# A change to a kernel

A Trainium2 kernel in raw Bass. Each change is traced through the code before it is run; then its result is given, and at the end why.

## The inputs

The reference program's inputs, by name, type and shape:

~~~text
x: float32 [4, 512, 512]
ctx_2048: float32 [4, 64, 512]
mask_BxS2_bk0: bool [4, 64]
L0_attn_Wq: float32 [2048, 512]
L0_attn_Wk: float32 [512, 512]
L0_attn_Wv: float32 [512, 512]
L0_attn_Wo: float32 [512, 2048]
L0_ffn_router_weight: float32 [8, 512]
L0_ffn_router_bias: float32 [8]
L0_ffn_gate_up_proj: float32 [8, 512, 1024]
L0_ffn_gate_up_proj_bias: float32 [8, 1024]
L0_ffn_down_proj: float32 [8, 512, 512]
L0_ffn_down_proj_bias: float32 [8, 512]
~~~

## The kernel

This version passes the check below. Parts that the changes do not touch are left out, as marked.

~~~python
from contextlib import ExitStack
import numpy as np
import concourse.bass as bass
from concourse import mybir
F32 = mybir.dt.float32
F32R = mybir.dt.float32r
U32 = mybir.dt.uint32
U8 = mybir.dt.uint8
I32 = mybir.dt.int32
BF16 = mybir.dt.bfloat16
ALU = mybir.AluOpType
ACT = mybir.ActivationFunctionType
AX = mybir.AxisListType
P = 128
B, L, D = 4, 512, 512
T = B * L
TT = T // P
# ... lines 18 to 21 left out
MEM = 64
E, I = 8, 512
# ... lines 24 to 32 left out
TILE = 256
NT = 2 * T // TILE + E - 1
REGIONS = E * T // TILE + NT
NX = NT - E
ROW = D + E
# ... lines 38 to 50 left out
def ln_stats(nc, dve, s, norms):
# ... lines 52 to 57 left out
    for pre, t, src, stats, mv, var_eps in norms:
        k = t % 2
        dve.wait_ge(s[pre + "aggr_done"], t + 1)
        nc.vector.tensor_scalar(var_eps[:, k, 0:1], mv[:, k, 1:2], EPS, None, ALU.add).then_inc(s[pre + "eps_done"], 1)
        nc.vector.tensor_scalar(var_eps[:, k, 1:2], mv[:, k, 0:1], -1.0, None, ALU.mult).then_inc(s[pre + "eps_done"], 1)
def ln_norm(nc, pool, s, pre, t, src, dst, var_eps, half, rstd):
# ... lines 64 to 67 left out
    nc.gpsimd.tensor_scalar(dst, src, var_eps[:, k, 1:2], rstd[:, k:k + 1], ALU.add, ALU.mult).then_inc(s[pre + "norm_done"], 1)
def decoder_layer(nc, x, ctx, ctx_cols, mem_mask, wqkv, wo_rows, router_cols, router_b, gu_w, gu_b, down_w, down_b,
                  cos_t, sin_t, causal_t, ident_t, iota_t, out):
    stack = ExitStack()
    with stack:
# ... lines 73 to 76 left out
        x_res = sb("x_res", [P, TT, D])
# ... lines 78 to 89 left out
        xn = [sa("xn_hi", [P, DC, T], F32R), sa("xn_lo", [P, DC, T], F32R)]
# ... lines 91 to 326 left out
        def dve_masked(dve, n, hb):
            wait(dve, s["ptrans_done"], 3 * n - 6)
            for i in (3, 2, 1, 0):
# ... lines 330 to 334 left out
                nc.vector.tensor_tensor_reduce(
                    out=probs[:, hb, P_AT[i]:P_AT[i] + (i + 1) * P], in0=S_BANK[k][:, at:at + (i + 1) * P],
                    in1=causal[:, (QB - 1 - i) * P:L], scale=-HD ** -0.5, scalar=-NEG, op0=ALU.add, op1=ALU.min,
# ... lines 338 to 371 left out
        def dve_oadd(dve, n, odd, pairs_before):
# ... lines 373 to 375 left out
            nc.vector.tensor_tensor(o_f[r:r + HD, :], O_BANK[0:HD, :], o_part, ALU.add).then_inc(s["oadd_done"], 1)
# ... lines 377 to 379 left out
        def dve_woacc(dve, m, b, t, src=WO_BANK):
            dve.wait_ge(s["wo_done"], 4 * m + t + 1)
            tile = x_res[:, b * QB + t, :]
            nc.vector.tensor_tensor(tile, src[:, :], tile, ALU.add).then_inc(s["wo_out_done"], 1)
# ... lines 384 to 427 left out
        def pool_rope(pool, m, r, mb):
# ... lines 429 to 432 left out
            nc.gpsimd.tensor_tensor(rope[0:rows, (mb + r) % 2, :], rope[0:rows, (mb + r) % 2, :], rot[0:rows, :], ALU.add).then_inc(s["rope_sum"], 1)
        def pool_norm(pool, n, hb):
            pool.wait_ge(s["recip_done"], n + 1)
            settled(pool)
            for i in (3, 2, 1, 0):
                row = probs[:, hb, P_AT[i]:P_AT[i] + (i + 1) * P]
                nc.gpsimd.tensor_scalar(row, row, row_inv[:, hb, i:i + 1], 0.0, ALU.mult, ALU.add).then_inc(s["pnorm_done"], 1)
# ... lines 440 to 479 left out
        with nc.Block() as block:
# ... lines 481 to 496 left out
            def _(pe):
                pe.wait_ge(s["ident_in"], 16)
                pe.wait_ge(s["zero_done"], 4)
                for t in range(TT):
# ... lines 501 to 515 left out
                pe.wait_ge(s["ln_lo"], TT)
# ... lines 517 to 528 left out
            def _(act):
# ... lines 530 to 533 left out
                for t in range(TT):
# ... lines 535 to 556 left out
            def _(dve):
# ... lines 558 to 564 left out
                for t in range(TT + 3):
                    if t < TT:
# ... lines 567 to 598 left out
            def _(pool):
                nc.gpsimd.memset(half[:, :], -0.5).then_inc(s["half_done"], 1)
                pool.wait_ge(s["half_done"], 1)
                for t in range(TT):
# ... lines 603 to 622 left out
        h_rows = nc.dram_tensor("h_rows", (T, ROW), F32, kind="Internal").ap()
# ... lines 624 to 629 left out
        mask_u8 = st("mask_u8", [P, B * MEM], U8)
# ... lines 631 to 647 left out
        iota = st("iota", [P, E])
        logits = st("logits", [P, 2, E])
        top = st("top", [P, TT, 8])
        top_at = st("top_at", [P, TT, 8], U32)
        top_f = st("top_f", [P, TT, 2])
        g_exp = st("g_exp", [P, TT, 2])
        g_den = st("g_den", [P, TT])
        g_w = st("g_w", [P, TT, 2])
        one_hot = st("one_hot", [P, TT, 2, E])
        pick = st("pick", [P, TT, 2, E])
        share = st("share", [P, TT, E])
        chosen = st("chosen", [P, TT, E], BF16)
        place = st("place", [P, QB, E])
        placed = st("placed", [P, QB, 2, E])
        pos = st("pos", [P, TT, 2], U32)
        pos_hi = st("pos_hi", [P, 2, 2 * QB], U32)
        pos_f = st("pos_f", [P, 2, 2 * QB])
        tok_id = st("tok_id", [P, TT])
        row_iota = st("row_iota", [P, 1])
        lane_iota = st("lane_iota", [P, P])
# ... lines 668 to 670 left out
        empty_id = st("empty_id", [P, NT, 2])
        tile_row = st("tile_row", [P, NX, 2])
        row_hot = st("row_hot", [P, 2 * NT], F32R)
        empty = st("empty", [P, 2 * NT])
        expert_row = st("expert_row", [P, 1])
        before_me = st("before_me", [P, P], BF16)
        ones = st("ones", [P, P], BF16)
        e_start = st("e_start", [P, E + 1])
        e_rows = st("e_rows", [P, E + 1])
        e_iota = st("e_iota", [P, E + 1])
        t_iota = st("t_iota", [P, NT])
        k_tile = st("k_tile", [P, E - 1])
        upto = st("upto", [P, E + 1, E + 1])
        count = st("count", [P, E + 1])
        over = st("over", [P, E + 1, E - 1])
        n_tiles = st("n_tiles", [P, E + 1])
        summed = st("summed", [P, E + 1, E + 1])
        tiles_to = st("tiles_to", [P, E + 1])
        tiles_from = st("tiles_from", [P, E + 1])
        shift = st("shift", [P, E + 1])
        passed = st("passed", [P, NX, E])
        tile_e = st("tile_e", [P, NX])
        tile_hot = st("tile_hot", [P, NT, E + 1])
        shifted = st("shifted", [P, NX, E + 1])
        tile_shift = st("tile_shift", [P, NX])
        tile_w = st("tile_w", [P, NX], I32)
        first_row = st("first_row", [P, E, 2])
        gu_raw = st("gu_raw", [P, IB, DC, 2, P])
        dn_raw = st("dn_raw", [P, IB, D])
        gu = [st("gu_hi", [P, IB, DC, 2, P], F32R), st("gu_lo", [P, IB, DC, 2, P], F32R)]
        dn = [st("dn_hi", [P, IB, D], F32R), st("dn_lo", [P, IB, D], F32R)]
        bias_raw = st("bias_raw", [P, 2, IB, 2])
        bias = st("bias", [P, 2, IB, 2])
        bias_add = st("bias_add", [P, IB, 2])
        down_raw = st("down_raw", [P, D])
        down_bias = st("down_bias", [P, D], F32R)
        expert_hot = st("expert_hot", [P, NT], F32R)
        idx = st("idx", [P, 2 * NT], U32)
        xg = st("xg", [P, 2, 2, ROW])
        xts = [st("xt_hi", [P, 2, DC, TILE], F32R), st("xt_lo", [P, 2, DC, TILE], F32R)]
        sh_mul = st("sh_mul", [P, 2, E])
        sh = st("sh", [P, 3, 2])
        gate = st("gate", [P, 2, TILE])
        up = st("up", [P, 2, TILE])
        sig = st("sig", [P, 2, TILE])
        act_st = [st("act_hi", [P, 2, TILE], F32R), st("act_lo", [P, 2, TILE], F32R)]
        y = ctx_raw
        names2 = []
# ... lines 719 to 725 stand in the diff
                   "rank_mm", "down_in", "down_hi", "down_lo", "row_done", "lane_done", "slots_mm", "slots_done", "hot_first", "hot_done", "idx_mm", "empty_done", "idx_done", "place_done", "pos_done", "h_in0", "h_in1", "h_in2", "h_in3", "share_in", "acc_in",
                   "count_mm", "table", "table_done",
                   "gu_in0", "gu_in1", "gu_in2", "gu_in3", "dn_in0", "dn_in1", "dn_in2", "dn_in3", "b_in0", "b_in1", "rows_in0", "rows_in1",
                   "gu_hi_done", "gu_lo_first", "gu_lo_done", "dn_hi_done", "dn_lo_done", "bias_add_done", "bias_done", "shm_done", "sh_done",
                   "xtr", "xt_hi_done", "xt_lo_done", "gu_mm", "gate_done", "up_done", "sig_done", "glu_done", "act_done",
                   "ah_done", "al_done", "dn_mm", "y_first", "ys_done", "y_add"]
        CONSTS = 16
        z = {name: sem("z_" + name) for name in names2}
        M_TR, M_SC, A_TR, A_OUT, H_TR, H_LOG, RANK, SLOTS = bank
        LATE_IDX = bank[5]
        IDX_AT = P
        def pe_m_trans(pe, t):
            pe.wait_ge(z["m_norm_done"], t + 1)
            wait(pe, z["mt_done"], t)
            for c in range(DC):
                last = nc.tensor.transpose(M_TR[:, c * P:(c + 1) * P], ln_t[:, t % 2, c * P:(c + 1) * P], ident[:, :])
            last.then_inc(z["mt_tr"], 1)
        def pe_m_scores(pe, t):
            if t == 0:
                pe.wait_ge(z["ctx_t_in"], 16)
            pe.wait_ge(z["mt_done"], t + 1)
            wait(pe, z["m1"], t)
            for c in range(DC):
                last = nc.tensor.matmul(M_SC[:, 0:MEM], xt[:, c, :], ctx_t[:, t // QB, c, :], start=(c == 0), stop=(c == DC - 1))
            last.then_inc(z["msc_done"], 1)
        def pe_a_trans(pe, t):
            pe.wait_ge(z["mexp_done"], t + 1)
            wait(pe, z["at_lo"], t)
            nc.tensor.transpose(A_TR[0:MEM, 0:P], m_sc[:, t % 2, :], ident[:, :]).then_inc(z["at_tr"], 1)
        def pe_read(pe, t):
            if t % QB == 0:
                pe.wait_ge(z["ctx_lo_done"], t // QB + 1)
            pe.wait_ge(z["at_lo"], t + 1)
            wait(pe, z["x_mem"], t)
            nc.tensor.matmul(A_OUT[:, :], a_st[:, :], ctx_hi[:, t // QB, :], start=True, stop=False)
            nc.tensor.matmul(A_OUT[:, :], a_st[:, :], ctx_lo[:, t // QB, :], start=False, stop=True).then_inc(z["read_done"], 1)
        def pe_h_trans(pe, t):
            pe.wait_ge(z["h_norm_done"], t + 1)
            wait(pe, z["ht_done"], t)
            for c in range(DC):
                last = nc.tensor.transpose(H_TR[:, c * P:(c + 1) * P], ln_h[:, t % H_BUFS, c * P:(c + 1) * P], ident[:, :])
            last.then_inc(z["ht_tr"], 1)
        def pe_logits(pe, t):
            if t == 0:
                pe.wait_ge(z["rw_in"], 16)
            pe.wait_ge(z["ht_done"], t + 1)
            wait(pe, z["l1"], t)
# ... lines 773 to 775 left out
        def pe_rank(pe, q):
            if q == 0:
                pe.wait_ge(z["const_done"], CONSTS - 1)
# ... lines 779 to 782 left out
            nc.tensor.matmul(to, before_me[:, :], chosen[:, t0:t0 + QB, :], start=True, stop=False)
            for t in range(t0 + QB - 1):
                n = QB if t < t0 else t0 + QB - 1 - t
                last = nc.tensor.matmul(to[:, QB - n:QB, :], ones[:, :], chosen[:, t:t + 1, :].to_broadcast([P, n, E]),
                                        start=False, stop=(t == t0 + QB - 2))
            last.then_inc(z["rank_mm"], 1)
            if q == B - 1:
                for t in range(TT):
                    last = nc.tensor.matmul(H_LOG[:, 0:E], ones[:, :], chosen[:, t, :], start=(t == 0), stop=(t == TT - 1))
# ... lines 792 to 803 left out
        def pe_idx_rest(pe):
            pe.wait_ge(z["hot_done"], 2)
            nc.tensor.matmul(LATE_IDX[:, 0:2 * NX], slots[:, :], row_hot[:, 2 * E:2 * NT], start=True, stop=True).then_inc(z["idx_mm"], 1)
# ... lines 807 to 809 left out
        def dve_first_tiles(dve):
            dve.wait_ge(z["const_done"], CONSTS - 1)
            nc.vector.tensor_tensor(tile_hot[:, 0:E, :], e_iota[:, :].unsqueeze(1).to_broadcast([P, E, E + 1]),
                                    t_iota[:, 0:E].unsqueeze(2).to_broadcast([P, E, E + 1]), ALU.is_equal).then_inc(z["hot_first"], 1)
            nc.vector.tensor_scalar(row_hot[:, 0:2 * E], first_row[:, :, :].rearrange("p e h -> p (e h)"), row_iota[:, 0:1], None,
                                    ALU.is_equal).then_inc(z["hot_first"], 1)
            nc.vector.tensor_scalar(expert_hot[:, 0:E], t_iota[:, 0:E], expert_row[:, 0:1], None, ALU.is_equal).then_inc(z["hot_first"], 1)
        def dve_idx(dve, mm, lo, hi, src):
            dve.wait_ge(z["idx_mm"], mm)
            dve.wait_ge(z["const_done"], CONSTS)
            nc.vector.scalar_tensor_tensor(out=empty[:, lo:hi], in0=src, scalar=0.0, in1=empty_id[:, :, :].rearrange("p t h -> p (t h)")[:, lo:hi],
                                           op0=ALU.is_equal, op1=ALU.mult).then_inc(z["empty_done"], 1)
            dve.wait_ge(z["empty_done"], mm)
            nc.vector.scalar_tensor_tensor(out=idx[:, lo:hi], in0=src, scalar=-1.0, in1=empty[:, lo:hi],
                                           op0=ALU.add, op1=ALU.add).then_inc(z["idx_done"], 1)
# ... lines 825 to 837 left out
            nc.scalar.activation(m_sc[:, k, :], m_sc[:, k, :], ACT.Exp, bias=m_neg[:, k, 1:2], accum_out=m_neg[:, k, 2:3]).then_inc(z["mexp_done"], 1)
        def act_at(act, t):
            act.wait_ge(z["at_tr"], t + 1)
            wait(act, z["read_done"], t)
            act_split(a_st[0:MEM, :], A_TR[0:MEM, 0:P], z["at_hi"])
        def act_ht(act, t):
            act.wait_ge(z["ht_tr"], t + 1)
            wait(act, z["log_done"], t - 1)
            nc.scalar.activation(ht[:, t % 2, :, :], H_TR[:, :].rearrange("p (c n) -> p c n", c=DC), ACT.Copy).then_inc(z["ht_done"], 1)
        def act_gate_exp(act, q):
            act.wait_ge(z["diff_done"], 2 * q + 1)
            t0 = q * QB
            nc.scalar.activation(g_exp[:, t0:t0 + QB, 1], g_exp[:, t0:t0 + QB, 0], ACT.Exp).then_inc(z["gexp_done"], 1)
        def dve_logits(dve, t):
            dve.wait_ge(z["log_done"], t + 1)
            wait(dve, z["topi_done"], t - 1)
            nc.vector.tensor_tensor(logits[:, t % 2, :], H_LOG[:, 0:E], rb[:, :], ALU.add).then_inc(z["l1"], 1)
        def dve_m_scores(dve, t):
            b, k = t // QB, t % 2
            dve.wait_ge(z["msc_done"], t + 1)
            wait(dve, z["at_tr"], t - 1)
            nc.vector.tensor_tensor_reduce(out=m_sc[:, k, :], in0=M_SC[:, 0:MEM], in1=mask_add[:, b, :], scale=M_SCALE, scalar=NEG,
                                           op0=ALU.add, op1=ALU.max, accum_out=m_neg[:, k, 0:1]).then_inc(z["m1"], 1)
        def dve_m_neg(dve, t):
            k = t % 2
            dve.wait_ge(z["m1"], t + 1)
            nc.vector.tensor_scalar(m_neg[:, k, 1:2], m_neg[:, k, 0:1], -1.0, None, ALU.mult).then_inc(z["m3"], 1)
        def dve_top(dve, t):
            dve.wait_ge(z["l1"], t + 1)
            nc.vector.max(top[:, t, :], logits[:, t % 2, :]).then_inc(z["top_done"], 1)
        def dve_top_at(dve, t):
            dve.wait_ge(z["top_done"], t + 1)
            nc.vector.max_index(top_at[:, t, :], top[:, t, :], logits[:, t % 2, :]).then_inc(z["topi_done"], 1)
        def dve_m_sum(dve, t):
            k = t % 2
            dve.wait_ge(z["mexp_done"], t + 1)
            wait(dve, z["x_mem"], t - 1)
            nc.vector.reciprocal(m_inv[:, k, 0:1], m_neg[:, k, 2:3]).then_inc(z["msum_inv"], 1)
        def dve_m_inv(dve, t):
            k = t % 2
            dve.wait_ge(z["msum_inv"], t + 1)
            nc.vector.tensor_tensor(m_inv[:, k, 1:2], m_inv[:, k, 0:1], valid[:, t // QB:t // QB + 1], ALU.mult).then_inc(z["m_inv_done"], 1)
        def dve_q_diff(dve, q):
            t0, t1 = q * QB, q * QB + QB
            dve.wait_ge(z["topi_done"], t1)
            nc.vector.tensor_tensor(g_exp[:, t0:t1, 0], top[:, t0:t1, 1], top[:, t0:t1, 0], ALU.subtract).then_inc(z["diff_done"], 1)
            nc.vector.tensor_copy(top_f[:, t0:t1, :], top_at[:, t0:t1, 0:2]).then_inc(z["diff_done"], 1)
        def dve_q_hot(dve, q):
            t0, t1 = q * QB, q * QB + QB
            if q == 0:
                dve.wait_ge(z["small_in"], 48)
            dve.wait_ge(z["diff_done"], 2 * q + 2)
            nc.vector.tensor_tensor(one_hot[:, t0:t1, :, :].rearrange("p t j e -> p (t j) e"),
                                    top_f[:, t0:t1, :].rearrange("p t j -> p (t j)").unsqueeze(2).to_broadcast([P, 2 * QB, E]),
                                    iota[:, :].unsqueeze(1).to_broadcast([P, 2 * QB, E]), ALU.is_equal).then_inc(z["gate_step"], 1)
            dve.wait_ge(z["gexp_done"], q + 1)
            nc.vector.tensor_scalar(g_den[:, t0:t1], g_exp[:, t0:t1, 1], 1.0, None, ALU.add).then_inc(z["gate_step"], 1)
            dve.wait_ge(z["gate_step"], 5 * q + 1)
            nc.vector.tensor_tensor(chosen[:, t0:t1, :], one_hot[:, t0:t1, 0, :], one_hot[:, t0:t1, 1, :], ALU.add).then_inc(z["sel_done"], 1)
            dve.wait_ge(z["gate_step"], 5 * q + 2)
            nc.vector.reciprocal(g_w[:, t0:t1, 0], g_den[:, t0:t1]).then_inc(z["gate_step"], 1)
        def dve_q_share(dve, q):
            t0, t1 = q * QB, q * QB + QB
            dve.wait_ge(z["gate_step"], 5 * q + 3)
            nc.vector.tensor_tensor(g_w[:, t0:t1, 1], g_w[:, t0:t1, 0], g_exp[:, t0:t1, 1], ALU.mult).then_inc(z["gate_step"], 1)
            dve.wait_ge(z["gate_step"], 5 * q + 4)
            nc.vector.tensor_tensor(pick[:, t0:t1, :, :].rearrange("p t j e -> p (t j) e"),
                                    one_hot[:, t0:t1, :, :].rearrange("p t j e -> p (t j) e"),
                                    g_w[:, t0:t1, :].rearrange("p t j -> p (t j)").unsqueeze(2).to_broadcast([P, 2 * QB, E]), ALU.mult).then_inc(z["gate_step"], 1)
            dve.wait_ge(z["gate_step"], 5 * q + 5)
            nc.vector.tensor_tensor(share[:, t0:t1, :], pick[:, t0:t1, 0, :], pick[:, t0:t1, 1, :], ALU.add).then_inc(z["share_done"], 1)
        def dve_q_place(dve, q):
            t0, t1 = q * QB, q * QB + QB
            dve.wait_ge(z["rank_mm"], q + 1)
            nc.vector.tensor_tensor(place[:, :, :], RANK[:, 0:QB * E].rearrange("p (t e) -> p t e", t=QB),
                                    e_start[:, 0:E].unsqueeze(1).to_broadcast([P, QB, E]), ALU.add).then_inc(z["place_done"], 1)
            dve.wait_ge(z["place_done"], 3 * q + 1)
            for j in range(2):
                last = nc.vector.tensor_tensor(placed[:, :, j, :], one_hot[:, t0:t1, j, :], place[:, :, :], ALU.mult)
                last.then_inc(z["place_done"], 1)
            dve.wait_ge(z["place_done"], 3 * q + 3)
            with nc.allow_low_precision(reason="whole numbers below 2**15, summed in float32"):
                nc.vector.reduce_sum(pos[:, t0:t1, :].rearrange("p t j -> p (t j)"), placed[:, :, :, :].rearrange("p t j e -> p (t j) e"),
                                     AX.X).then_inc(z["pos_done"], 1)
        def dve_q_rows(dve, q):
            here = pos[:, q * QB:(q + 1) * QB, :].rearrange("p t j -> p (t j)")
            dve.wait_ge(z["pos_done"], 4 * q + 1)
            nc.vector.tensor_scalar(pos_hi[:, 0, :], here, 7, None, ALU.logical_shift_right).then_inc(z["pos_done"], 1)
            nc.vector.tensor_scalar(pos_hi[:, 1, :], here, P - 1, None, ALU.bitwise_and).then_inc(z["pos_done"], 1)
            dve.wait_ge(z["pos_done"], 4 * q + 3)
            wait(dve, z["lane_done"], 2 * QB * q)
            nc.vector.tensor_copy(pos_f[:, :, :], pos_hi[:, :, :]).then_inc(z["pos_done"], 1)
            dve.wait_ge(z["pos_done"], 4 * q + 4)
            wait(dve, z["slots_mm"], q)
            nc.vector.tensor_tensor(at_row[:, :, :], lane_iota[:, :].unsqueeze(1).to_broadcast([P, 2 * QB, P]),
                                    pos_f[:, 0, :].unsqueeze(2).to_broadcast([P, 2 * QB, P]), ALU.is_equal).then_inc(z["row_done"], 1)
        def pool_q_lanes(pool, q):
            pool.wait_ge(z["pos_done"], 4 * q + 4)
            wait(pool, z["slots_mm"], q)
            for n in range(2 * QB):
                t = q * QB + n // 2
                nc.gpsimd.tensor_scalar(at_lane[:, n, :], lane_iota[:, :], pos_f[:, 1, n:n + 1], tok_id[:, t:t + 1],
                                        ALU.is_equal, ALU.mult).then_inc(z["lane_done"], 1)
        def dve_q_lanes(dve, q):
            for n in range(2 * QB):
                t = q * QB + n // 2
                nc.vector.tensor_scalar(at_lane[:, n, :], lane_iota[:, :], pos_f[:, 1, n:n + 1], tok_id[:, t:t + 1],
                                        ALU.is_equal, ALU.mult).then_inc(z["lane_done"], 1)
        def dve_table(dve):
# ... lines 947 to 954 left out
            then(nc.vector.tensor_tensor(over[:, :, :], count[:, :].unsqueeze(2).to_broadcast([P, E1, X]),
                                         k_tile[:, :].unsqueeze(1).to_broadcast([P, E1, X]), ALU.is_gt))
# ... lines 957 to 961 left out
            then(nc.vector.tensor_tensor(passed[:, :, :], tiles_to[:, 0:E].unsqueeze(1).to_broadcast([P, NX, E]),
                                         t_iota[:, 0:NX].unsqueeze(2).to_broadcast([P, NX, E]), ALU.is_le))
            nc.vector.scalar_tensor_tensor(out=shift[:, :], in0=tiles_from[:, :], scalar=-float(TILE // P), in1=e_rows[:, :],
                                           op0=ALU.mult, op1=ALU.add).then_inc(z["table"], 1)
# ... lines 966 to 968 left out
            then(nc.vector.tensor_tensor(tile_hot[:, E:NT, :], e_iota[:, :].unsqueeze(1).to_broadcast([P, NX, E1]),
                                         tile_e[:, :].unsqueeze(2).to_broadcast([P, NX, E1]), ALU.is_equal))
            then(nc.vector.tensor_tensor(shifted[:, :, :], tile_hot[:, E:NT, :], shift[:, :].unsqueeze(1).to_broadcast([P, NX, E1]), ALU.mult))
            then(nc.vector.reduce_sum(tile_shift[:, :], shifted[:, :, :], AX.X))
            then(nc.vector.scalar_tensor_tensor(out=tile_row[:, :, 0], in0=t_iota[:, 0:NX], scalar=float(TILE // P), in1=tile_shift[:, :],
                                                op0=ALU.mult, op1=ALU.add))
            then(nc.vector.tensor_scalar(tile_row[:, :, 1], tile_row[:, :, 0], 1.0, None, ALU.add))
            nc.vector.tensor_scalar(row_hot[:, 2 * E:2 * NT], tile_row[:, :, :].rearrange("p t h -> p (t h)"), row_iota[:, 0:1], None,
                                    ALU.is_equal).then_inc(z["hot_done"], 1)
            nc.vector.tensor_scalar(expert_hot[:, E:NT], tile_e[:, :], expert_row[:, 0:1], None, ALU.is_equal).then_inc(z["hot_done"], 1)
# ... lines 979 to 981 left out
        def dve_x_mem(dve, t):
            dve.wait_ge(z["read_done"], t + 1)
            dve.wait_ge(z["m_inv_done"], t + 1)
            nc.vector.scalar_tensor_tensor(out=x_res[:, t, :], in0=A_OUT[:, :], scalar=m_inv[:, t % 2, 1:2], in1=x_res[:, t, :],
                                           op0=ALU.mult, op1=ALU.add).then_inc(z["x_mem"], 1)
        M_AT, EXP_AT, READ_AT, ADD_AT, H_AT, TOP_AT = range(1, 7)
        ROUNDS = TT + TOP_AT + 3
        def on(step, k, t_of):
            if 0 <= k - t_of < TT:
# ... lines 991 to 1019 left out
        def pool_rows(pool, tau):
            k = tau % 2
            if tau == 0:
                for n in range(H_BUFS):
                    pool.wait_ge(z[f"h_in{n}"], 16 * TT // H_BUFS)
                pool.wait_ge(z["share_in"], 16 * B)
                pool.wait_ge(z["const_done"], CONSTS)
# ... lines 1027 to 1031 left out
            for h in range(2):
                nc.gpsimd.indirect_dma_start(out=xg[:, k, h, :], out_offset=None, in_=h_rows,
                                             in_offset=bass.IndirectOffsetOnAxis(ap=idx[:, 2 * tau + h:2 * tau + h + 1], axis=0),
                                             bounds_check=T - 1, oob_is_err=False).then_inc(z[f"rows_in{k}"], 16)
        def pool_y(pool, tau):
# ... lines 1037 to 1041 left out
            for h in range(2):
                nc.gpsimd.indirect_dma_start(out=out_rows, out_offset=bass.IndirectOffsetOnAxis(ap=idx[:, 2 * tau + h:2 * tau + h + 1], axis=0),
                                             in_=y[:, 2 * k + h, :], in_offset=None, bounds_check=T - 1, oob_is_err=False,
                                             compute_op=ALU.add).then_inc(z["y_add"], 16)
# ... lines 1046 to 1063 left out
        def dve_bias(dve, tau):
            k = tau % 2
            dve.wait_ge(z[f"b_in{k}"], 16 * (tau // 2 + 1))
            nc.vector.tensor_tensor(bias[:, k, :, :], bias_raw[:, k, :, :], bias_add[:, :, :], ALU.add).then_inc(z["bias_done"], 1)
        def dve_shares(dve, tau):
            k = tau % 2
            dve.wait_ge(z[f"rows_in{k}"], 32 * (tau // 2 + 1))
            nc.vector.tensor_tensor(sh_mul[:, :, :], xg[:, k, :, D:D + E], tile_hot[:, tau:tau + 1, 0:E].to_broadcast([P, 2, E]),
# ... lines 1072 to 1076 left out
        def pe_rows(pe, tau):
            k = tau % 2
            pe.wait_ge(z[f"rows_in{k}"], 32 * (tau // 2 + 1))
            for half_ in range(2):
                wait(pe, z["xt_lo_done"], 2 * (tau - 1) + half_ + 1)
                for c in range(2):
                    for h in range(2):
                        at = (2 * c + h) * P
                        cc = 2 * half_ + c
                        last = nc.tensor.transpose(XT[half_][:, at:at + P], xg[:, k, h, cc * P:(cc + 1) * P], ident[:, :])
# ... lines 1087 to 1099 left out
        def pe_gu(pe, u):
# ... lines 1101 to 1106 left out
            for side in range(2):
                first = True
                for c in range(DC):
                    for sp_, mp in PASSES:
                        last = nc.tensor.matmul(GU_BANK[u % 3][:, side * TILE:(side + 1) * TILE], gu[sp_][:, ib, c, side, :], xts[mp][:, k, c, :],
# ... lines 1112 to 1129 left out
                    last = nc.tensor.matmul(Y_BANK[n % 3][:, :], act_st[sp_][:, w, h * P:(h + 1) * P], dn[mp][:, ib, :],
                                            start=False, stop=(ib == IB - 1 and (sp_, mp) == PASSES[-1]))
                if h == 0 and ib == IB - 1:
                    last.then_inc(z["y_first"], 1)
            last.then_inc(z["dn_mm"], 1)
        def dve_gu(dve, u):
            tau, ib = divmod(u, IB)
            k, w = tau % 2, u % 2
            if ib == 0:
                dve.wait_ge(z["bias_done"], tau + 1)
            dve.wait_ge(z["gu_mm"], 2 * u + 2)
            nc.vector.tensor_scalar(gate[:, w, :], GU_BANK[u % 3][:, 0:TILE], bias[:, k, ib, 0:1], LIMIT, ALU.add, ALU.min).then_inc(z["gate_done"], 1)
            wait(dve, z["al_done"], u - 1)
            nc.vector.tensor_scalar(up[:, w, :], GU_BANK[u % 3][:, TILE:2 * TILE], bias[:, k, ib, 1:2], LIMIT + 1.0, ALU.add, ALU.min).then_inc(z["up_done"], 1)
        def dve_act(dve, u):
            w = u % 2
            dve.wait_ge(z["sig_done"], u + 1)
            nc.vector.tensor_tensor(sig[:, w, :], sig[:, w, :], gate[:, w, :], ALU.mult).then_inc(z["glu_done"], 1)
            dve.wait_ge(z["glu_done"], u + 1)
            nc.vector.scalar_tensor_tensor(out=up[:, w, :], in0=up[:, w, :], scalar=1.0 - LIMIT, in1=sig[:, w, :],
                                           op0=ALU.max, op1=ALU.mult).then_inc(z["act_done"], 1)
        def dve_al(dve, u):
            w = u % 2
            dve.wait_ge(z["ah_done"], u + 1)
            dve_lo(act_st[1][:, w, :], up[:, w, :], act_st[0][:, w, :], z["al_done"])
        def act_sigmoid(act, u):
            w = u % 2
            act.wait_ge(z["gate_done"], u + 1)
            wait(act, z["act_done"], u - 1)
            nc.scalar.activation(sig[:, w, :], gate[:, w, :], ACT.Sigmoid, scale=ALPHA).then_inc(z["sig_done"], 1)
        def act_hi(act, u):
            w = u % 2
            act.wait_ge(z["act_done"], u + 1)
            wait(act, z["dn_mm"], u - 1)
            act_split(act_st[0][:, w, :], up[:, w, :], z["ah_done"])
        def act_y(act, tau):
            k = tau % 2
            act.wait_ge(z["sh_done"], tau + 1)
            wait(act, z["y_add"], 32 * (tau - 1))
            for h in range(2):
                if h == 0:
                    act.wait_ge(z["y_first"], tau + 1)
                else:
                    act.wait_ge(z["dn_mm"], IB * (tau + 1))
                nc.scalar.activation(y[:, 2 * k + h, :], Y_BANK[(2 * tau + h) % 3][:, :], ACT.Copy, scale=sh[:, tau % 3, h:h + 1]).then_inc(z["ys_done"], 1)
        NU = NT * IB
        with nc.Block() as block:
# ... lines 1177 to 1184 stand in the diff
                sp.dma_start(rb[:, :], router_b.rearrange("(o e) -> o e", o=1).partition_broadcast(P)).then_inc(z["small_in"], 16)
                sp.dma_start(iota[:, :], iota_t).then_inc(z["small_in"], 16)
                sp.wait_ge(z["const_done"], 1)
                for at in (0, 32):
                    sp.dma_start(down_raw[at:at + E, :], down_b).then_inc(z["down_in"], 16)
                for u in range(IB):
                    sp_gu(sp, 0, u)
                    sp_dn(sp, 0, u)
                def share_rows(q):
                    sp.wait_ge(z["share_done"], q + 1)
                    sp.dma_start(h_rowsr[:, q * QB:(q + 1) * QB, D:ROW], share[:, q * QB:(q + 1) * QB, :]).then_inc(z["share_in"], 16)
                for t in range(TT):
                    sp.wait_ge(z["h_norm_done"], t + 1)
                    sp.dma_start(h_rowsr[:, t, 0:D], ln_h[:, t % H_BUFS, :]).then_inc(z[f"h_in{t % H_BUFS}"], 16)
                    if t % QB == QB - 1:
                        b = t // QB
                        sp.dma_start(outr[:, b * QB:(b + 1) * QB, :], x_res[:, b * QB:(b + 1) * QB, :]).then_inc(z["acc_in"], 16)
                        if b >= 2:
                            share_rows(b - 2)
                    if t >= TT - FIRST_LO:
                        sp_gu(sp, 1, t - TT + IB + FIRST_LO)
                share_rows(B - 2)
                share_rows(B - 1)
                experts = {tau: tau for tau in range(E)}
                for u in range(IB + FIRST_LO, NU + IB - 1):
                    if u < NU:
                        if u == E * IB:
                            sp.wait_ge(z["table_done"], 1)
                        if u % IB == 0 and u >= E * IB:
                            experts[u // IB] = sp.value_load(tile_w[0:1, u // IB - E:u // IB - E + 1], min_val=0, max_val=E - 1)
                        sp_gu(sp, experts[u // IB], u)
                    sp_dn(sp, experts[(u - IB + 1) // IB], u - IB + 1)
                sp.wait_ge(z["y_add"], 32 * NT)
            @block.tensor
            def _(pe):
                for k in range(ROUNDS):
                    on(lambda t: pe_m_trans(pe, t), k, M_AT)
                    on(lambda t: pe_a_trans(pe, t), k, READ_AT)
                    on(lambda t: pe_h_trans(pe, t), k, H_AT)
                    on(lambda t: pe_m_scores(pe, t), k, M_AT)
                    on(lambda t: pe_read(pe, t), k, READ_AT)
                    on(lambda t: pe_logits(pe, t), k, H_AT)
                    on_q(lambda q: pe_rank(pe, q), k, 1)
                    on_q(lambda q: pe_slots(pe, q), k, 3)
                pe.wait_ge(z["mt_done"], TT)
                pe.wait_ge(z["m1"], TT)
                pe.wait_ge(z["x_mem"], TT)
                pe_idx_first(pe)
                pe.wait_ge(z["l1"], TT)
# ... lines 1234 to 1237 left out
                for u in range(NU):
# ... lines 1239 to 1244 left out
                    if ib == IB - 1 and tau + 2 < NT:
                        pe_rows(pe, tau + 2)
            @block.scalar
            def _(act):
                for k in range(ROUNDS):
                    on(lambda t: act_mt(act, t), k, M_AT)
                    if k == M_AT:
                        act_ctx(act, 0)
                    on(lambda t: act_at(act, t), k, READ_AT)
                    on(lambda t: act_ht(act, t), k, H_AT)
                    on(lambda t: act_m_exp(act, t), k, EXP_AT)
                    if M_AT < k < M_AT + B:
                        act_ctx(act, k - M_AT)
                    on_q(lambda q: act_gate_exp(act, q), k, 0)
                    if TOP_AT < k <= TOP_AT + IB:
                        act_gu_hi(act, k - TOP_AT - 1)
                    if k == TOP_AT + IB + 1:
                        act_dn_hi(act, 0)
                    if k == H_AT:
                        act.wait_ge(z["down_in"], 32)
                        act_split(down_bias[:, :], down_raw[:, :], z["down_hi"])
                act_slots(act)
                act_rows(act, 0)
                for u in range(NU):
                    tau, ib = divmod(u, IB)
                    act_sigmoid(act, u)
                    if u + IB < NU:
                        act_gu_hi(act, u + IB)
                    act_hi(act, u)
                    if u + 1 < NU:
                        act_dn_hi(act, u + 1)
                    if ib == 2 and tau + 1 < NT:
                        act_rows(act, tau + 1)
                    if ib == 1 and tau:
                        act_y(act, tau - 1)
                act_y(act, NT - 1)
            @block.vector
            def _(dve):
                for k in range(ROUNDS):
                    if k == 0:
                        nc.vector.memset(count[:, :], 0.0).then_inc(z["bias_add_done"], 1)
                        nc.vector.memset(bias_add[:, :, 0:1], 0.0).then_inc(z["bias_add_done"], 1)
                        nc.vector.memset(bias_add[:, :, 1:2], 1.0).then_inc(z["bias_add_done"], 1)
                    on(lambda t: dve_m_scores(dve, t), k, EXP_AT)
                    on_q(lambda q: dve_q_hot(dve, q), k, 1)
                    on(lambda t: dve_m_neg(dve, t), k, EXP_AT)
                    on_q(lambda q: dve_q_share(dve, q), k, 2)
                    on(lambda t: dve_x_mem(dve, t), k, ADD_AT)
                    norms = [("m_", k, x_res[:, k, :], stats, mv, var_eps)] if k < TT else []
                    t = k - ADD_AT
                    if 0 <= t < TT:
                        dve.wait_ge(z["x_mem"], t + 1)
# ... lines 1297 to 1303 stand in the diff
                        nc.vector.reduce_max(valid[:, :], mask_f[:, :, :], AX.X).then_inc(z["mask_tab"], 1)
                        dve.wait_ge(z["mask_tab"], 3)
# ... lines 1306 to 1312 stand in the diff
                    on(lambda t: dve_logits(dve, t), k, TOP_AT)
                    on(lambda t: dve_top(dve, t), k, TOP_AT)
                    on(lambda t: dve_top_at(dve, t), k, TOP_AT)
                    on_q(lambda q: dve_q_diff(dve, q), k, 0)
                    on(lambda t: dve_m_sum(dve, t), k, EXP_AT)
                    on_q(lambda q: dve_q_place(dve, q), k, 2)
                    on_q(lambda q: dve_q_rows(dve, q), k, 2)
                    on_q(lambda q: dve_q_lanes(dve, q) if q >= B // 2 else None, k, 2)
                    on(lambda t: dve_m_inv(dve, t), k, EXP_AT)
                    if k == TOP_AT:
                        dve.wait_ge(z["down_hi"], 1)
                        nc.vector.tensor_tensor(down_bias[32:2 * 32, :], down_raw[32:2 * 32, :], down_bias[32:2 * 32, :].bitcast(F32),
                                                ALU.subtract).then_inc(z["down_lo"], 1)
                dve_idx(dve, 1, 0, 2 * E, SLOTS[:, IDX_AT:IDX_AT + 2 * E])
                dve.wait_ge(z["bias_add_done"], 4)
                dve_bias(dve, 0)
                dve_rows(dve, 0)
                dve.wait_ge(z["hot_first"], 3)
                dve_shares(dve, 0)
                dve_table(dve)
                for u in range(NU):
                    tau, ib = divmod(u, IB)
                    dve_gu(dve, u)
                    if u == 0:
                        dve_idx(dve, 2, 2 * E, 2 * NT, LATE_IDX[:, 0:2 * NX])
                    if u + IB - 1 < NU:
                        dve_gu_lo(dve, u + IB - 1)
                    dve_act(dve, u)
                    dve_dn_lo(dve, u)
                    dve_al(dve, u)
                    if ib == 2 and tau + 1 < NT:
                        dve_rows(dve, tau + 1)
                        dve_shares(dve, tau + 1)
                    if ib == 3 and tau + 1 < NT:
# ... lines 1347 to 1367 stand in the diff
                        ln_norm(nc, pool, z, "m_", k, x_res[:, k, :], ln_t[:, k % 2, :], var_eps, half, rstd)
                    t = k - ADD_AT
                    if 0 <= t < TT:
# ... lines 1371 to 1376 stand in the diff
                    if k in FIRST_LO_AT:
                        pool_first_lo(pool, FIRST_LO_AT.index(k))
                pool_rows(pool, 0)
                pool_rows(pool, 1)
                for tau in range(NT):
                    if tau + 2 < NT:
                        pool_rows(pool, tau + 2)
                    pool_y(pool, tau)
def _laid_out(inputs):
    x, ctx = inputs["x"], inputs["ctx_2048"]
    wq, wk, wv, wo = (inputs[f"L0_attn_W{n}"] for n in "qkvo")
    router, gate_up = inputs["L0_ffn_router_weight"], inputs["L0_ffn_gate_up_proj"]
    by_group = np.concatenate([w.reshape(GROUPS, -1, D) for w in (wq, wk, wv)], axis=1)
    return {
        "x": x,
        "ctx": ctx,
        "ctx_cols": ctx.reshape(B, MEM, DC, P).transpose(3, 0, 2, 1),
        "mask": inputs["mask_BxS2_bk0"],
        "wqkv": by_group.reshape(GROUPS, 3 * P, DC, P).transpose(0, 3, 2, 1).reshape(GROUPS * P, DC, 3 * P),
        "wo_rows": wo.reshape(D, GROUPS, 2, P).transpose(1, 3, 2, 0).reshape(GROUPS * P, 2, D),
        "router_cols": router.reshape(E, DC, P).transpose(2, 1, 0),
        "router_bias": inputs["L0_ffn_router_bias"],
        "gate_up": gate_up.reshape(E, DC, P, IB, P, 2).transpose(0, 3, 2, 1, 5, 4).reshape(E * IB * P, DC, 2, P),
        "gate_up_bias": inputs["L0_ffn_gate_up_proj_bias"],
        "down": inputs["L0_ffn_down_proj"],
        "down_bias": inputs["L0_ffn_down_proj_bias"],
    }
def _constants():
    inv = (1.0 / 10000.0 ** (np.arange(0, HD, 2, dtype=np.float32) / HD)).astype(np.float32)
    angle = (np.arange(L, dtype=np.float32)[:, None] * inv[None, :]).astype(np.float32)
    row = (np.arange(P) % HD) // 2
    sign = np.where(np.arange(P) % 2 == 0, -1.0, 1.0)[:, None]
    cos = np.cos(angle.astype(np.float64)).T[row].astype(np.float32)
    sin = (np.sin(angle.astype(np.float64)).T[row] * sign).astype(np.float32)
    causal = np.where(np.arange(L)[None, :] - (L - P) <= np.arange(P)[:, None], 0.0, NEG).astype(np.float32)
    iota = np.broadcast_to(np.arange(E, dtype=np.float32), (P, E)).copy()
    return {"cos": cos, "sin": sin, "causal": causal, "ident": np.eye(P, dtype=np.float32), "iota": iota}
def kernel(**inputs):
    import concourse.bacc as bacc
    from concourse.bass_utils import run_bass_kernel_spmd
    nc = bacc.Bacc("TRN2", target_bir_lowering=False, num_devices=1, dynamic_dma_scratch_size=1024)
    arrays, args = {}, []
    for name, a in _laid_out({name: np.asarray(a) for name, a in inputs.items()}).items():
        arrays[f"in_{name}"] = np.ascontiguousarray(a)
    for name, a in _constants().items():
        arrays[f"const_{name}"] = a
    for name, a in arrays.items():
        args.append(nc.dram_tensor(name, a.shape, mybir.dt.from_np(a.dtype), kind="ExternalInput").ap())
# ... lines 1425 to 1428 left out
~~~

## The check

Each version is built for the chip and then run in the instruction-level simulator with its race detector on. The run must end, and the outputs must be finite and agree with the reference within bounds. A version can fail by a data race, a semaphore race, a deadlock, NaN or inf, wrong values, a read of memory that it has not written, or a refusal by the build. The simulator fills memory that was never written with NaN and refuses most reads of bytes that still belong to an earlier tile.

## Change 1, to the kernel above

~~~diff
--- before.py
+++ after.py
@@ -719,7 +719,7 @@
         for pre in ("m_", "h_"):
             names2 += [pre + e for e in ("stat_done", "aggr_done", "eps_done", "rstd_done", "norm_done")]
         names2 += ["mem_in", "rw_in", "small_in", "ctx_hi_done", "ctx_lo_done", "ctx_t_in",
-                   "mask_tab",
+                   "mask_tab", "mask_in",
                    "mt_tr", "mt_done", "msc_done", "m1", "m3", "mexp_done", "msum_inv", "m_inv_done", "at_tr", "at_hi", "at_lo",
                    "read_done", "x_mem", "ht_tr", "ht_done", "log_done", "l1", "top_done", "topi_done",
                    "const_done", "diff_done", "gexp_done", "gate_step", "sel_done", "share_done",
@@ -1177,8 +1177,8 @@
             @block.sync
             def _(sp):
                 ctx_tokens = ctx.rearrange("b m d -> m b d")
+                sp.dma_start(mask_u8[:, :], mem_mask.rearrange("(o b) m -> o (b m)", o=1).partition_broadcast(P)).then_inc(z["mask_in"], 16)
                 sp.dma_start(ctx_t[:, :, :, :], ctx_cols).then_inc(z["ctx_t_in"], 16)
-                sp.dma_start(mask_u8[:, :], mem_mask.rearrange("(o b) m -> o (b m)", o=1).partition_broadcast(P)).then_inc(z["small_in"], 16)
                 sp.dma_start(rw[:, :, :], router_cols).then_inc(z["rw_in"], 16)
                 for half_ in range(2):
                     sp.dma_start(ctx_raw[half_ * MEM:(half_ + 1) * MEM, :, :], ctx_tokens).then_inc(z["mem_in"], 16)
@@ -1297,7 +1297,7 @@
                         norms.append(("h_", t, x_res[:, t, :], stats_h, mv_h, var_eps_h))
                     ln_stats(nc, dve, z, norms)
                     if k == M_AT:
-                        dve.wait_ge(z["small_in"], 48)
+                        dve.wait_ge(z["mask_in"], 16)
                         nc.vector.tensor_copy(mask_f[:, :, :], mask_u8[:, :].rearrange("p (b m) -> p b m", b=B)).then_inc(z["mask_tab"], 1)
                         dve.wait_ge(z["mask_tab"], 1)
                         nc.vector.tensor_scalar(mask_add[:, :, :], mask_f[:, :, :], -1.0, -MASKED / M_SCALE, ALU.add, ALU.mult).then_inc(z["mask_tab"], 1)
@@ -1306,7 +1306,8 @@
                     if k == READ_AT:
                         dve_first_tiles(dve)
                     if k == EXP_AT:
-                        dve.wait_ge(z["small_in"], 48)
+                        dve.wait_ge(z["small_in"], 32)
+                        dve.wait_ge(z["const_done"], CONSTS)
                         nc.vector.tensor_tensor(upto[:, :, :], e_iota[:, :].unsqueeze(1).to_broadcast([P, E + 1, E + 1]),
                                                 e_iota[:, :].unsqueeze(2).to_broadcast([P, E + 1, E + 1]), ALU.is_le).then_inc(z["bias_add_done"], 1)
                     on(lambda t: dve_at(dve, t), k, READ_AT)
@@ -1347,21 +1348,6 @@
                         dve_bias(dve, tau + 1)
             @block.gpsimd
             def _(pool):
-                nc.gpsimd.memset(down_raw[:, :], 0.0).then_inc(z["const_done"], 1)
-                for view, steps, base, by_row in ((tok_id[:, :], [[P, TT]], 1, 1), (e_start[:, :], [[T, E + 1]], 0, 0), (e_rows[:, :], [[T // P, E + 1]], TILE // P, 0),
-                                                   (first_row[:, :, :], [[T // P, E], [1, TILE // P]], 0, 0),
-                                                   (e_iota[:, :], [[1, E + 1]], 0, 0), (t_iota[:, :], [[1, NT]], 0, 0), (k_tile[:, :], [[TILE, E - 1]], TILE, 0),
-                                                   (row_iota[:, :], [[0, 1]], 0, 1), (lane_iota[:, :], [[1, P]], 0, 0),
-                                                   (empty_id[:, :, :], [[0, NT], [P, 2]], T + 1, 1), (expert_row[:, :], [[0, 1]], 0, 1)):
-                    nc.gpsimd.iota(view, steps, base=base, channel_multiplier=by_row,
-                                   allow_small_or_imprecise_dtypes=True).then_inc(z["const_done"], 1)
-                pool.wait_ge(z["const_done"], 12)
-                nc.gpsimd.tensor_scalar(expert_row[32:2 * 32, :], expert_row[32:2 * 32, :], -32.0, None, ALU.add).then_inc(z["const_done"], 1)
-                pool.wait_ge(z["const_done"], 13)
-                nc.gpsimd.memset(ones[:, :], 1.0).then_inc(z["const_done"], 1)
-                pool.wait_ge(z["const_done"], 14)
-                nc.gpsimd.affine_select(before_me[:, :], ones[:, :], [[1, P]], ALU.is_gt, 0.0, base=0, channel_multiplier=-1).then_inc(z["const_done"], 1)
-                nc.gpsimd.memset(xg[:, :, :, :], 0.0).then_inc(z["const_done"], 1)
                 for k in range(ROUNDS):
                     if k < TT:
                         wait(pool, z["mt_tr"], k - 1)
@@ -1371,6 +1357,22 @@
                         wait(pool, z["ht_tr"], t + 1 - H_BUFS)
                         wait(pool, z[f"h_in{t % H_BUFS}"], 16 * (t // H_BUFS))
                         ln_norm(nc, pool, z, "h_", t, x_res[:, t, :], ln_h[:, t % H_BUFS, :], var_eps_h, half, rstd_h)
+                    if k == M_AT:
+                        nc.gpsimd.memset(down_raw[:, :], 0.0).then_inc(z["const_done"], 1)
+                        for view, steps, base, by_row in ((tok_id[:, :], [[P, TT]], 1, 1), (e_start[:, :], [[T, E + 1]], 0, 0), (e_rows[:, :], [[T // P, E + 1]], TILE // P, 0),
+                                                           (first_row[:, :, :], [[T // P, E], [1, TILE // P]], 0, 0),
+                                                           (e_iota[:, :], [[1, E + 1]], 0, 0), (t_iota[:, :], [[1, NT]], 0, 0), (k_tile[:, :], [[TILE, E - 1]], TILE, 0),
+                                                           (row_iota[:, :], [[0, 1]], 0, 1), (lane_iota[:, :], [[1, P]], 0, 0),
+                                                           (empty_id[:, :, :], [[0, NT], [P, 2]], T + 1, 1), (expert_row[:, :], [[0, 1]], 0, 1)):
+                            nc.gpsimd.iota(view, steps, base=base, channel_multiplier=by_row,
+                                           allow_small_or_imprecise_dtypes=True).then_inc(z["const_done"], 1)
+                        pool.wait_ge(z["const_done"], 12)
+                        nc.gpsimd.tensor_scalar(expert_row[32:2 * 32, :], expert_row[32:2 * 32, :], -32.0, None, ALU.add).then_inc(z["const_done"], 1)
+                        pool.wait_ge(z["const_done"], 13)
+                        nc.gpsimd.memset(ones[:, :], 1.0).then_inc(z["const_done"], 1)
+                        pool.wait_ge(z["const_done"], 14)
+                        nc.gpsimd.affine_select(before_me[:, :], ones[:, :], [[1, P]], ALU.is_gt, 0.0, base=0, channel_multiplier=-1).then_inc(z["const_done"], 1)
+                        nc.gpsimd.memset(xg[:, :, :, :], 0.0).then_inc(z["const_done"], 1)
                     if M_AT <= k < M_AT + B:
                         pool_ctx(pool, k - M_AT)
                     on_q(lambda q: pool_q_lanes(pool, q) if q < B // 2 else None, k, 2)
~~~

### Trace

1. Hunks in order.
   - Names: `names2` gains `mask_in`, so semaphore `z_mask_in` exists.
   - SP: the `mask_u8` DMA moves ahead of the `ctx_t` DMA and increments `mask_in` by 16 instead of `small_in`.
   - DVE at `k == M_AT`: the wait `small_in` 48 becomes `mask_in` 16. It guards the `tensor_copy` from `mask_u8` to `mask_f`.
   - DVE at `k == EXP_AT`: `small_in` 48 becomes `small_in` 32, and a wait for `const_done` at `CONSTS` is added before the write of `upto`.
   - Pool: the constant block (memset `down_raw`, 11 iotas, `expert_row`, `ones`, `before_me`, `xg`) leaves the head of the queue.
   - Pool: the same block reappears inside round `k == M_AT`, after the norms and before `pool_ctx`.

2. Constants used below: T = 2048, TT = 16, B = 4, and QB is 4 tokens tiles per q. `range(1, 7)` gives M_AT 1, EXP_AT 2, READ_AT 3, ADD_AT 4, H_AT 5, TOP_AT 6. ROUNDS = 16 + 6 + 3 = 25, so k runs 0 to 24.

3. Does the new name have a writer and a matching wait? The DMA increments `mask_in` by 16 once, and DVE waits for 16, the full count. The Trainium skill's DMA page ("Why a DMA increments its semaphore by 16") says only the full 16 shows that all data landed, and here only one DMA feeds the semaphore. `mask_u8` is therefore complete before `mask_f` is written. The DMA is first on SP with no wait ahead of it, so DVE cannot stall there.

4. Count of `const_done` in the moved block: the memset gives 1 and the 11 iotas reach 12. `wait_ge(12)` is then met, `tensor_scalar` gives 13, `ones` 14, `affine_select` 15, `xg` 16. This matches `CONSTS = 16`. The internal waits at 12, 13 and 14 moved with the block, so the `expert_row` update still follows its iota and `before_me` still follows `ones`.

5. Can Pool reach the block? At k = 0 and 1 it runs `wait(pool, z["mt_tr"], k - 1)` and the `m_` norms of tiles 0 and 1. Those need DVE's `ln_stats` of rounds 0 and 1. In round 1 `ln_stats` precedes the mask wait, and in round 0 DVE issues memsets and `ln_stats`. No printed DVE wait in rounds 0 or 1 names `const_done`. Pool gets through.

6. Does the new DVE wait in round 2 form a cycle with Pool? DVE needs `const_done` 16, produced in Pool's round 1 after `ln_norm` of tile 1. That norm needs statistics DVE issued in round 1. Pool's block needs nothing from DVE round 2. `xg` is zeroed before the wait passes. No cycle shows here.

7. SP holds at `sp.wait_ge(z["const_done"], 1)` before the `down_raw` DMAs. Everything the first rounds need (`mask_u8`, `ctx_t`, `rw`, `ctx_raw`, then `rb` and `iota`) is issued above that wait. The memset on `down_raw` still precedes both DMAs through that same wait. ACT reads `down_raw` only at k = 5 after `down_in` 32, so the later memset remains ordered.

8. Readers of the moved constants.
   - `upto` reads `e_iota` in round 2 after `const_done` 16.
   - `dve_first_tiles` in round 3 waits for 15 and reads `e_iota`, `t_iota`, `first_row`, `row_iota` and `expert_row`, all produced at or before 13.
   - `pe_rank` waits for 15 and reads `before_me` and `ones`.
   - Could `xg`'s increment stand in for `affine_select`'s at 15? The skill's GPSIMD page says each core starts N+1 only after finishing its share of N, and completion needs all eight cores, so increment 15 belongs to `affine_select`.
   - `pool_q_lanes` reads `lane_iota` and `tok_id` after `pos_done`, produced by DVE from `e_start` well after round 2.

9. The removed `small_in` 48 at M_AT also covered `rb` and `iota`. Their readers are `dve_logits` (`rb`, from k = 6) and `dve_q_hot` (`iota`). DVE's round-2 wait for `small_in` 32 takes both DMAs in full, so data order survives.

10. What now feeds `small_in`? The block of SP is printed from its start through the `iota` DMA. Before the change the increments were `mask_u8`, `rb` and `iota`: 3 × 16 = 48. After it they are `rb` and `iota`: 2 × 16 = 32. Could a left-out line add another 16? Then the old total would have been 64 and a wait at 48 would not have meant all three small inputs; the old value 48 equals exactly the three printed DMAs, and the new wait of 32 equals the two left.

11. Which waits on `small_in` remain? The diff rewrites two, at M_AT and EXP_AT. A third stands in `dve_q_hot`, untouched:
    `if q == 0:`
    `dve.wait_ge(z["small_in"], 48)`.
    The semaphore peaks at 32, so 32 ≥ 48 never holds.

12. Is it reached? DVE calls `on_q(lambda q: dve_q_hot(dve, q), k, 1)` each round. The body of `on_q` is left out, but `gate_step`, `sel_done` and `share_done` come only from these functions, and ROUNDS with its extra 3 fits an offset after the last tile of each q. For q = 0 tile 3 has its top in round 6 + 3 = 9, so offset 1 puts the call about round 10. The earlier rounds pass as steps 3 to 9 show, and DVE then stops at the first instruction of q = 0.

13. Spread of the stall. DVE issues nothing more, so `x_mem`, the LayerNorm statistics and `l1` stop. `chosen` never gets written, so PE's rank matmuls starve. Pool then waits for statistics. SP waits for `h_norm_done` of later tiles or `share_done` 1 in `share_rows(0)`. No engine increments `small_in` any further; the run cannot end.

14. Remaining place: `bias_add_done` reaches 4 from three memsets and `upto`, unchanged. The new semaphore adds one name; whether the total stays within the 256 on the core, of which some are reserved, cannot be formed from printed lines, though one more is small growth.

15. Weighing. No access in the printed lines loses its order before round 10, and each moved constant is produced before its first read. The fault is certain on every schedule: a leftover wait for 48 on a semaphore whose increments now total 32. The forecast is a hang, with DVE stuck in `dve_q_hot` at q = 0.

Verdict before the run: it deadlocks (chance of passing: 3 in 100).

### Result

The version deadlocked.

~~~text
DeadlockException: Deadlock detected!
simulate(): machine quiescent with 10 timeline(s) still parked — deadlock:
  The program has branches, so an instruction said to be still to come may never run.
  Core 0: DVE is stuck at I-22182 (EventSemaphore, just before kernel.py:890): z_small_in (Sem161) is 32 and must be >= 48. Everything found on this core that adds to it has run; SP I-14726 (DMACopy, kernel.py:1186) is the last in program order.
  Core 0: PL is stuck at I-24360 (TensorTensor, kernel.py:66): z_m_eps_done (Sem151) is 20 and must be >= 22. DVE I-22205 (TensorScalarPtr, kernel.py:61) would add 1, but comes 14 instructions after I-22182, where DVE is stuck; 11 more instructions would add to it.
  Core 0: SP is stuck at I-14753 (DMACopy, kernel.py:1198): z_h_norm_done (Sem158) is 6 and must be >= 7. PL I-24368 (TensorScalarPtr, kernel.py:68) would add 1, but comes 4 instructions after I-24360, where PL is stuck; 9 more instructions would add to it.
  Core 0: PE is stuck at I-16454 (EventSemaphore, just before kernel.py:760): z_at_lo (Sem177) is 7 and must be >= 8. DVE I-22211 (TensorTensor, kernel.py:981) would add 1, but comes 18 instructions aft
~~~

## Trying a fix

Step 11 found it: the message has DVE at I-22182 with `z_small_in` at 32 against 48, which is the `q == 0` wait in `dve_q_hot`. The PL, SP and PE lines follow from that stall; the message is cut after PE. This leftover wait must ask for 32.

~~~diff
--- before.py
+++ after.py
@@ -886,5 +886,5 @@
             t0, t1 = q * QB, q * QB + QB
             if q == 0:
-                dve.wait_ge(z["small_in"], 48)
+                dve.wait_ge(z["small_in"], 32)
             dve.wait_ge(z["diff_done"], 2 * q + 2)
             nc.vector.tensor_tensor(one_hot[:, t0:t1, :, :].rearrange("p t j e -> p (t j) e"),
~~~

The `rb` and `iota` DMAs bring `small_in` to 32, so the wait passes and still covers `iota` in full. The mask has its own wait on `mask_in`. No printed wait for 48 remains. The risk is a fault in later rounds that the stall hid, such as a left-out reader of a moved constant; the printed readers follow waits on `const_done`, so a pass is likely. Chance of passing: 92 in 100.

The patched version passed the check.

The pass confirms the diagnosis and the moved constants together; the patched version was not run on a chip. The patch cures the fault and gives up nothing of the change. "must ask for 32" is too strong: DVE already waits for `small_in` 32 at `EXP_AT`, earlier in its own queue, so dropping the wait in `dve_q_hot` would also keep the order.

## Why change 1 failed

The rule comes from the code and the message: a wait above the total of all increments can never be met. Before the change the mask DMA supplied one of the three increments of 16. `dve_q_hot` reads `iota`, not `mask_u8`, so the remaining full count is enough. A chip would hang too: the Trainium skill's page on debugging hangs names unsatisfiable semaphore waits as a cause.

The trace in hindsight. The forecast was right. Step 11 decided it, with step 10 supplying the total. Step 12 rested on the left-out body of `on_q` and placed the call "about round 10"; the count of 20 on `z_m_eps_done`, two for each of ten tiles, fits that. Step 10 inferred that no unseen line adds to `small_in`, and the value in the message settles it. In step 13 the account of PE is incomplete: PE already stands at `at_lo` 8, which is `pe_read` of tile 7, ahead of `pe_rank` in the same round. The failing run built, which settles step 14's doubt about the semaphore total. The trace named no second fault, and the patched version showed none.

To carry over. When a DMA or any other increment is moved off a semaphore, total what the old semaphore can still reach and compare every remaining wait on it, including waits inside helper functions that the change does not touch.
